# A change to a kernel

A Trainium2 kernel in raw Bass. Each change is traced through the code before it is run; then its result is given, and at the end why.

## The inputs

From the reference program:

~~~python
kernel_name = 'mk_adaln_ffn_d2_seqx_r8_19e266'
~~~

The reference program's inputs, by name, type and shape:

~~~text
x: float32 [16, 128, 128]
fside_BxSxS_0: float32 [16, 128, 128]
itok_B_18_1004: int32 [16]
itok_B_0_2: int32 [16]
L0_cond_Wq: float32 [128, 128]
L0_cond_bq: float32 [128]
L0_cond_Wk: float32 [128, 128]
L0_cond_bk: float32 [128]
L0_cond_Wv: float32 [128, 128]
L0_cond_bv: float32 [128]
L0_cond_Wo: float32 [128, 128]
L0_cond_bo: float32 [128]
L0_cond_b_prev: float32 [1, 1, 128]
L0_cond_b_self: float32 [1, 1, 128]
L0_ffn_gate_w: float32 [128, 24]
L0_ffn_gate_b: float32 [24]
L0_ffn_w1: float32 [24, 128, 512]
L0_ffn_b1: float32 [24, 512]
L0_ffn_w2: float32 [24, 512, 128]
L0_ffn_b2: float32 [24, 128]
L1_cond_W1: float32 [128, 32]
L1_cond_b1: float32 [32]
L1_cond_v: float32 [32]
L1_ffn_gate_w: float32 [8, 128]
L1_ffn_w_gate: float32 [8, 128, 176]
L1_ffn_w_up: float32 [8, 128, 176]
L1_ffn_w_down: float32 [8, 176, 128]
L1_ffn_sw_gate: float32 [128, 352]
L1_ffn_sw_up: float32 [128, 352]
L1_ffn_sw_down: float32 [352, 128]
~~~

## The kernel

This version passes the check below. Parts that the changes do not touch are left out, as marked.

~~~python
from contextlib import ExitStack
import concourse.bass as bass
from concourse import mybir
ALU = mybir.AluOpType
ACT = mybir.ActivationFunctionType
AX_X = mybir.AxisListType.X
F32 = mybir.dt.float32
BF16 = mybir.dt.bfloat16
I32 = mybir.dt.int32
U32 = mybir.dt.uint32
P = 128
B = 16
H = 16
DH = P // H
NG, NJ = 4, 4
SCALE = float(DH) ** -0.5
BIG = 1.0e30
# ... lines 18 to 38 left out
def attention_moe_kernel(nc, a, out, at_dram, ids_dram, ys_dram):
    ctx = ExitStack()
    with ctx:
        def sb(name, shape, dt=F32):
            return ctx.enter_context(nc.sbuf_tensor(name, shape, dt))
        def bank(name):
            return ctx.enter_context(nc.psum_tensor(name, [P, 512], F32))
        def sem(name):
            return ctx.enter_context(nc.semaphore(name))
        banks = [bank(f"bank{i}") for i in range(8)]
        ident = sb("ident", [P, P])
        identb = sb("identb", [P, P], BF16)
        before = sb("before", [P, P], BF16)
        onesb = sb("onesb", [P, P], BF16)
        ind = sb("ind", [P, H])
# ... lines 54 to 57 left out
        region_of = sb("region_of", [P, E0])
        lens_i = sb("lens_i", [P, B], I32)
        lens = sb("lens", [P, B])
        nolen = sb("nolen", [P, B])
        keymask = sb("keymask", [P, B])
# ... lines 63 to 81 left out
        wq, wk, wv, wo = (sb(n, [P, P]) for n in ("wq", "wk", "wv", "wo"))
        cols = sb("cols", [P, 7])
        boB = sb("boB", [P, P])
        gate0 = sb("gate0", [P, E0])
        gate0bB = sb("gate0bB", [P, E0])
# ... lines 87 to 97 left out
        wsd = sb("wsd", [P, len(NSH), P])
        xin = [sb(f"xin{i}", [P, P]) for i in range(2)]
        fin = [sb(f"fin{i}", [P, P]) for i in range(2)]
        xfT = [sb(f"xfT{i}", [P, 2 * P]) for i in range(2)]
        kA = [sb(f"kA{i}", [P, P]) for i in range(2)]
        qb, prod = (sb(n, [P, P]) for n in ("qb", "prod"))
        valid = sb("valid", [P, B, P])
# ... lines 105 to 117 stand in the diff
        pT = [sb(f"pT{i}", [P, NJ * P]) for i in range(2)]
        den, rec = sb("den", [P, H]), sb("rec", [P, H])
        t1, t2 = sb("t1", [P, P]), sb("t2", [P, P])
        att = [sb(f"att{i}", [P, P]) for i in range(2)]
        attT = [sb(f"attT{i}", [P, P]) for i in range(2)]
        aT = [sb(f"aT{i}", [P, P]) for i in range(2)]
        a_all = sb("a_all", [P, B, P])
        lg = sb("lg", [P, E0])
# ... lines 126 to 128 left out
        picked = [sb(f"picked{i}", [P, E0], BF16) for i in range(2)]
        onehot = sb("onehot", [P, B, 2, E0])
        gap = sb("gap", [P, B])
        held = sb("held", [P, E0])
        rank = sb("rank", [P, E0])
# ... lines 134 to 206 left out
        s_in = [sem(f"s_in{i}") for i in range(2)]
        t_in_ps = sem("t_in_ps")
        a_in_ps = sem("a_in_ps")
        y_read = sem("y_read")
        z_in_ps = sem("z_in_ps")
        x_read = sem("x_read")
        x_in_ps = sem("x_in_ps")
        xfT_ready = sem("xfT_ready")
        kqv_in_ps = sem("kqv_in_ps")
        kT_ready = sem("kT_ready")
# ... lines 217 to 228 stand in the diff
        pv_done = sem("pv_done")
        att_ready = sem("att_ready")
        att_in_ps = sem("att_in_ps")
        attT_ready = sem("attT_ready")
        aT_in_ps = sem("aT_in_ps")
        aT_ready = sem("aT_ready")
        a_ready = sem("a_ready")
# ... lines 236 to 239 left out
        picks_ready = sem("picks_ready")
# ... lines 241 to 249 left out
        chain_q = sem("chain_q")
        chain_n = sem("chain_n")
        chain_m = sem("chain_m")
        chain_l = sem("chain_l")
        chain_r = sem("chain_r")
        chain_t = sem("chain_t")
        chain_c = sem("chain_c")
# ... lines 257 to 271 left out
        y_in_ps = sem("y_in_ps")
# ... lines 273 to 284 left out
        wt_in_ps = sem("wt_in_ps")
        silu_done = sem("silu_done")
        h_ready = sem("h_ready")
        out_acc = sem("out_acc")
        ob_ready = sem("ob_ready")
        ob_out = [sem(f"ob_out{i}") for i in range(2)]
# ... lines 291 to 302 stand in the diff
        CHAIN_TYPES = 12
        STEPS = B + 3
        ACT_COND, DVE_COND = 6, 5
        LEAD = 6
        def pipeline(eng, step):
            for i in range(LEAD):
# ... lines 309 to 312 left out
            for i in range(B, STEPS):
                step(i, i % 2, i // 2)
        def known(i):
            return type(i) is int
        def active(i, lag):
            return not known(i) or 0 <= i - lag < B
        def upto(v):
            return min(v, B) if known(v) else v
        def atleast(eng, s, v):
            if not known(v) or v > 0:
                eng.wait_ge(s, v)
# ... lines 324 to 336 left out
        def _(sp):
            def load(i, p, n):
                if known(i) and i >= B:
                    return
                if not known(i) or i >= 2:
                    sp.wait_ge(x_in_ps, i - 1)
                sp.dma_start(xin[p][:, :], a["x"][bass.ds(i, 1)].rearrange("o t d -> (o t) d")).then_inc(s_in[p], 16)
                sp.dma_start(fin[p][:, :], a["fside_BxSxS_0"][bass.ds(i, 1)].rearrange("o t d -> (o t) d")).then_inc(s_in[p], 16)
# ... lines 345 to 347 left out
            for n, ap in enumerate((a["L0_cond_b_prev"].rearrange("a b d -> d (a b)"),
                                    a["L0_cond_b_self"].rearrange("a b d -> d (a b)"),
                                    a["L0_cond_bk"].unsqueeze(1), a["L0_cond_bq"].unsqueeze(1))):
                sp.dma_start(cols[:, n:n + 1], ap).then_inc(w_att, 16)
            sp.dma_start(lens_i[:, :], a["itok_B_18_1004"].unsqueeze(0).broadcast_to([P, B])).then_inc(w_att, 16)
            sp.dma_start(wv[:, :], a["L0_cond_Wv"]).then_inc(w_att, 16)
            load(1, 1, 0)
            sp.dma_start(types_i[:, :], a["itok_B_0_2"].unsqueeze(0).broadcast_to([P, B])).then_inc(w_rest, 16)
            sp.dma_start(wo[:, :], a["L0_cond_Wo"]).then_inc(w_rest, 16)
            sp.dma_start(cols[:, 6:7], a["L0_cond_bv"].unsqueeze(1)).then_inc(w_rest, 16)
            sp.dma_start(cols[:, 4:5], a["L0_cond_bo"].unsqueeze(1)).then_inc(w_rest, 16)
            sp.dma_start(cols[0:A1, 5:6], a["L1_cond_b1"].unsqueeze(1)).then_inc(w_rest, 16)
            for dst, ap, n in ((boB, a["L0_cond_bo"], P), (gate0bB, a["L0_ffn_gate_b"], E0)):
                sp.dma_start(dst[:, :], ap.unsqueeze(0).broadcast_to([P, n])).then_inc(w_rest, 16)
            sp.dma_start(gate0[:, :], a["L0_ffn_gate_w"]).then_inc(w_rest, 16)
# ... lines 363 to 369 left out
            sp.dma_start(vcol[:, :], a["L1_cond_v"].unsqueeze(1)).then_inc(w_l1, 16)
# ... lines 371 to 378 left out
            def store(i):
                sp.wait_ge(a_ready, i - 2)
                sp.dma_start(at_dram[bass.ds(i - 3, 1)].rearrange("o t d -> (o t) d"),
                             a_all[:, bass.ds(i - 3, 1), :].rearrange("p o d -> p (o d)")).then_inc(a_stored, 16)
            def keep_w2(e):
                for k in range(2):
                    sp.dma_start(w2_all[:, bass.ds(e + k, 1), :].rearrange("p o f -> p (o f)"),
                                 a["L0_ffn_w2"][bass.ds(e + k, 1)].rearrange("o p f -> (o p) f")).then_inc(w2_in, 16)
# ... lines 387 to 390 left out
            sp.dma_start(b2_all, a["L0_ffn_b2"].unsqueeze(0).broadcast_to([P, E0, P])).then_inc(biases_in, 16)
# ... lines 392 to 397 left out
            for i in range(B, STEPS):
                store(i)
                for j in range((i - B) * ZERO_TILES, MAX_TILES, (STEPS - B) * ZERO_TILES):
                    sp.dma_start(ys_t[:, j:j + ZERO_TILES, :], zrow[:, :].unsqueeze(1).broadcast_to([P, ZERO_TILES, P])).then_inc(zeroed, 16)
# ... lines 402 to 404 left out
            def load_tile(j, r, wait):
                if wait is not None:
                    sp.wait_ge(gelu_done, C0 * wait)
                e = sp.value_load(table_i[0:1, bass.ds(j, 1)], min_val=0, max_val=E0 - 1)
                sp.dma_start(w1[r][:, :], w1_d[bass.ds(e, 1)].rearrange("o d f -> (o d) f")).then_inc(tile_in[r], 16)
# ... lines 410 to 424 left out
        def _(pool):
# ... lines 426 to 468 left out
            def expand(i, p):
                if not active(i, 0):
                    return
                pool.wait_ge(chain_q, 2 * i + 1)
                atleast(pool, a_in_ps, 4 * (i - 1))
                g.tensor_tensor(qexp[p][:, 0:NJ, :], qb[:, :].unsqueeze(1).broadcast_to([P, NJ, P]),
                                headmask[:, :].unsqueeze(2).broadcast_to([P, NJ, P]), ALU.mult).then_inc(qexp_pool, 1)
# ... lines 476 to 495 left out
            g.indirect_dma_start(tile_ids[:, :], None, ids_dram,
                                 bass.IndirectOffsetOnAxis(ap=tile_list[:, 0:1], axis=0)).then_inc(rows_in, 16)
            def gather_tile(j, r, wait):
                if wait is not None:
                    pool.wait_ge(xT_in_ps, wait)
                g.tensor_copy(row_r[r][:, :], tile_rows[:, bass.ds(j, 1)]).then_inc(copied, 1)
                pool.wait_ge(copied, j + 1)
                carry(pool)
                g.indirect_dma_start(xt[r][:, :], None, at_dram.rearrange("b t d -> (b t) d"),
                                     bass.IndirectOffsetOnAxis(ap=row_r[r][:, 0:1], axis=0)).then_inc(xt_in[r], 16)
# ... lines 506 to 520 left out
            for k in range(NB):
                if k >= 2:
                    mixed(pool, k - 2)
                for t in range(BLK):
                    for s, y in ((0, y1), (1, y2)):
                        n = 2 * (BLK * k + t) + s
                        g.indirect_dma_start(y[k % 2][:, t, :], None, ys_dram,
                                             bass.IndirectOffsetOnAxis(ap=yslot[:, n:n + 1], axis=0)).then_inc(gathered[k % 2], 16)
                if k > 0:
# ... lines 530 to 532 left out
                    pool.wait_ge(a_ready, B)
                    gates = lambda t: t[:, blk].unsqueeze(2).broadcast_to([P, BLK, P])
                    for n, (o, x, y, op) in enumerate(((mix1p, y1[k % 2], gates(g1), ALU.mult), (mix2p, y2[k % 2], gates(g2), ALU.mult),
                                                       (mix1p, mix1p, xr[k % 2][:, :, :], ALU.add), (mix2p, mix2p, a_all[:, blk, :], ALU.add))):
# ... lines 537 to 541 left out
        def _(pe):
            pe.wait_ge(w_att, 16 * 8)
            pe.wait_ge(pool_const, FIRST_CONSTS)
            for n, (w, c) in enumerate(((wk, 0), (wk, 1), (wq, 1))):
                mm_ = pe.matmul(psY[:, n:n + 1], w[:, :], cols[:, c:c + 1], start=True, stop=True)
            mm_.then_inc(cb_in_ps, 1)
            def scores(i, p, pair):
                if not active(i, 1):
                    return
# ... lines 551 to 557 stand in the diff
                        rows = slice(32 * g, 32 * g + 32)
                        m = pe.matmul(psA[half][:, j * P:(j + 1) * P], qexp[1 - p][rows, j, :], kA[1 - p][rows, :], start=True, stop=True)
                        if j == NJ - 1:
                            m.then_inc(a_in_ps, 1)
            def turned_weights(i, p, g):
                if not active(i, 1):
                    return
                pe.wait_ge(exp_done, 4 * (i - 1) + (g + 1))
                atleast(pe, pT_ready, 4 * (i - 1) + (g - 1))
                for j in range(NJ):
                    m = pe.transpose(psT[g % 2][:, j * P:(j + 1) * P], ps[g % 2][:, j, :], ident[:, :])
                m.then_inc(pT_in_ps, 1)
            def weighted_values(i, p, g):
                if not active(i, 1):
# ... lines 572 to 646 stand in the diff
            pe.transpose(psZ[:, 0:E1], gate1[:, :], ident[0:E1, 0:E1]).then_inc(gT_in_ps, 1)
            pe.wait_ge(plan_ready, 1)
            nl = pe.value_load(rounds[0:1, 0:1], min_val=MIN_TILES // RING - 1, max_val=MAX_TILES // RING - 1)
            def transpose_tile(j, r, n):
                pe.wait_ge(xt_in[r], 16 * (n + 1))
                pe.transpose(banks[4 + r % 2][:, 0:P], xt[r][:, :], ident[:, :]).then_inc(xT_in_ps, 1)
# ... lines 653 to 747 left out
                cond(0, n)
            for k in range(NB):
                ffn(k)
        @block.scalar
        def _(act):
            s = nc.scalar
# ... lines 754 to 761 stand in the diff
                act.wait_ge(pT_in_ps, 4 * (i - 1) + (g + 1))
# ... lines 763 to 788 stand in the diff
                    act.wait_ge(shift_ready, i)
# ... lines 790 to 795 stand in the diff
            act.wait_ge(gap_exp, 1)
            s.activation(gelu_warm[:, :], eg[:, 0:1], ACT.Gelu)
            act.wait_ge(plan_ready, 1)
            nl = act.value_load(rounds[0:1, 0:1], min_val=MIN_TILES // RING - 1, max_val=MAX_TILES // RING - 1)
            ys_t = ys_dram.rearrange("(j p) d -> j p d", p=P)
            act.wait_ge(zeroed, 16 * (MAX_TILES // ZERO_TILES))
            def send(j, r):
                act.wait_ge(y_ready, j + 1)
                act.dma_start(ys_t[bass.ds(j, 1)].rearrange("o p d -> (o p) d"), yb[r][:, :]).then_inc(y_out[r], 16)
            def round_of_tiles(n, first):
                for r in ring:
                    j = RING * n + r
                    for c in range(C0):
# ... lines 809 to 812 left out
                        s.activation(hT[r % 2][:, c, :], banks[c][:, 0:P], ACT.Gelu,
                                     bias=w1[r][:, F0 + c:F0 + c + 1]).then_inc(gelu_done, 1)
# ... lines 815 to 821 left out
            def cond(k, stage):
                bp, bd = 7 * k, DVE_COND * k
                if stage == 0:
                    act.wait_ge(c_pe, bp + 1)
                    s.activation(x2T[:, :], pc[:, :], ACT.Identity).then_inc(c_act, 1)
                if stage == 1:
                    act.wait_ge(c_pe, bp + 2)
                    s.activation(th[:, :], pd[0:A1, :], ACT.Tanh, bias=cols[0:A1, 5:6]).then_inc(c_act, 1)
# ... lines 830 to 834 left out
                if stage == 3:
                    act.wait_ge(c_pe, bp + 4)
                    s.activation(pnT[:, :], pd[:, :], ACT.Identity).then_inc(c_act, 1)
                if stage == 4:
                    act.wait_ge(c_pe, bp + 5)
                    atleast(act, out_acc, k - 1)
                    s.activation(plT[k % 2][:, :], pc[:, :], ACT.Identity).then_inc(c_act, 1)
                if stage == 5:
                    act.wait_ge(c_dve, bd + 4)
                    s.activation(e8[:, :, :].rearrange("p b e -> p (b e)"), ls8[:, :, :].rearrange("p b e -> p (b e)"), ACT.Exp).then_inc(c_act, 1)
# ... lines 845 to 857 left out
        def _(dve):
            v = nc.vector
            class Chain:
                def __init__(self, s, per):
                    self.s, self.per, self.k, self.base = s, per, 0, 0
                def start(self, b):
                    self.base, self.k = self.per * b, 0
                def add(self, ins):
                    self.k += 1
                    assert self.k <= self.per
                    ins.then_inc(self.s, 1)
                def link(self, ins):
                    self.add(ins)
                    dve.wait_ge(self.s, self.base + self.k)
                def join(self):
                    dve.wait_ge(self.s, self.base + self.k)
# ... lines 874 to 879 stand in the diff
            dve.wait_ge(cb_in_ps, 1)
            v.tensor_tensor(cbias[:, 0:1], psY[:, 0:1], cols[:, 2:3], ALU.add)
            v.tensor_tensor(cbias[:, 1:2], psY[:, 1:2], cols[:, 2:3], ALU.add)
            v.tensor_tensor(cbias[:, 2:3], psY[:, 2:3], cols[:, 3:4], ALU.add).then_inc(cb_ready, 1)
# ... lines 884 to 890 stand in the diff
            cc.link(v.tensor_reduce(headmask[:, :], ind[:, :].rearrange("p (g j) -> p j g", g=NG), AX_X, ALU.add))
            def types_constants():
                dve.wait_ge(w_rest, 16 * 8)
                cc.link(v.tensor_copy(types[:, :], types_i[:, :]))
                cc.add(v.tensor_tensor(valid[:, 2:, :], iota_k[:, :].unsqueeze(1).broadcast_to([P, B - 2, P]),
                                       lens[:, 2:].unsqueeze(2).broadcast_to([P, B - 2, P]), ALU.is_lt))
                cc.add(v.tensor_scalar(is_pre[:, :], types[:, :], 0.0, None, ALU.is_equal))
                cc.link(v.tensor_scalar(is_post[:, :], types[:, :], 1.0, None, ALU.is_equal))
                cc.link(v.tensor_tensor(tmp_b[:, :], is_pre[:, :], is_post[:, :], ALU.add))
                cc.link(v.tensor_scalar(is_cloze[:, :], tmp_b[:, :], -1.0, 1.0, ALU.mult, ALU.add))
                assert cc.k == CHAIN_TYPES
                cc.add(v.tensor_scalar(tmp_c[:, 0:1], iota_p[:, 0:1], 1.0, None, ALU.add))
                cc.link(v.tensor_scalar(tmp_c[:, 1:2], iota_p[:, 0:1], -1.0, float(P), ALU.mult, ALU.add))
# ... lines 904 to 911 stand in the diff
                view = psA[g % 2][:, :].rearrange("p (j k) -> p j k", j=NJ)
# ... lines 913 to 928 stand in the diff
                        return
                    sl = slotf[:, bass.ds(i - 3, 1), :].rearrange("p o k -> p (o k)")
                    if stage == 0:
                        cr.join()
                        cr.add(v.tensor_tensor(rsel[:, :, :], onehot[:, bass.ds(i - 3, 1), :, :].rearrange("p o k e -> p (o k) e"),
                                               rank[:, :].unsqueeze(1).broadcast_to([P, 2, E0]), ALU.mult))
                    if stage == 1:
                        cr.join()
                        cr.add(v.tensor_reduce(sl, rsel[:, :, :], AX_X, ALU.add))
                    if stage == 2:
                        cr.join()
                        atleast(dve, scattered, 32 * (i - 4))
                        carry(dve)
                        v.tensor_copy(slots[1 - p][:, :], sl).then_inc(slots_ready, 1)
                def pick_stage(stage):
                    if not active(i, 2):
                        return
                    b = i - 2
                    if stage == 0:
                        cl.join()
                        carry(dve)
                        cl.add(v.max(top8[:, :], lg[:, :]))
                    if stage == 1:
                        cl.join()
                        carry(dve)
                        cl.add(v.max_index(topi[:, :], top8[:, :], lg[:, :]))
                    if stage == 2:
                        cl.join()
                        cl.add(v.tensor_copy(topf[:, :], topi[:, 0:2]))
                    if stage == 3:
                        cl.join()
                        oh = onehot[:, bass.ds(b, 1), :, :].rearrange("p o k e -> p (o k) e")
                        cl.add(v.tensor_tensor(oh, iota_e[:, :].unsqueeze(1).broadcast_to([P, 2, E0]),
                                               topf[:, :].unsqueeze(2).broadcast_to([P, 2, E0]), ALU.is_equal))
# ... lines 963 to 1055 stand in the diff
            ct.link(v.tensor_tensor_scan(incl[:, :], ones_e[:, :], ntf[:, :], 0.0, ALU.mult, ALU.add))
            ct.add(v.tensor_tensor(excl[:, :], incl[:, :], ntf[:, :], ALU.subtract))
            ct.link(v.tensor_scalar(below[:, :], incl[:, :], iota_p[:, 0:1], None, ALU.is_le))
            ct.add(v.tensor_reduce(ej[:, :], below[:, :], AX_X, ALU.add))
            ct.link(v.tensor_tensor(under[:, :], below[:, :], incl[:, :], ALU.mult))
            ct.link(v.tensor_reduce(tj[:, :], under[:, :], AX_X, ALU.max))
            ct.link(v.tensor_tensor(tj[:, :], iota_p[:, :], tj[:, :], ALU.subtract))
            ct.link(v.scalar_tensor_tensor(out=tj[:, :], in0=ej[:, :], scalar=float(RUNS), in1=tj[:, :], op0=ALU.mult, op1=ALU.add))
# ... lines 1064 to 1083 left out
            v.tensor_copy(tile_rows[:, :], psX[:, 0:P]).then_inc(rows_ready, 1)
# ... lines 1085 to 1123 left out
            def cond(k, stage):
# ... lines 1125 to 1128 left out
                if stage == 0 and k == 0:
# ... lines 1130 to 1141 left out
                    dve.wait_ge(a_ready, B)
                    v.tensor_tensor(x2[:, blk, :], mix2[:, :, :], a_all[:, blk, :], ALU.add).then_inc(x2_first, 1)
                    v.engine_nop().then_inc(c_dve, 1)
                if stage == 1:
                    dve.wait_ge(c_pe, bp + 3)
                    cx.link(v.tensor_tensor(ms[:, :, :], pc[:, :].rearrange("p (b l) -> p b l", b=BLK), poolbias[:, blk, :], ALU.add))
                    v.tensor_reduce(nm[:, :], ms[:, :, :], AX_X, ALU.max, negate=True).then_inc(c_dve, 1)
                if stage == 2:
# ... lines 1150 to 1152 left out
                    v.tensor_tensor(pn[:, :, :], pe_[:, :, :], rs_[:, :].unsqueeze(2).broadcast_to([P, BLK, P]), ALU.mult).then_inc(c_dve, 1)
                if stage == 3:
# ... lines 1155 to 1157 left out
                    v.tensor_tensor(ls8[:, :, :], l8[:, :, :], nl8[:, :].unsqueeze(2).broadcast_to([P, BLK, E1]), ALU.subtract).then_inc(c_dve, 1)
# ... lines 1159 to 1193 left out
            def ffn(k):
                for c in range(NC1):
# ... lines 1196 to 1200 left out
                    if c < NE:
                        atleast(dve, h_ready, n)
                        cf[0] += 1
                        v.tensor_tensor(hu[:, :], sg[n % 2][:, :], banks[2 + n % 2][:, :], ALU.mult).then_inc(chain_h, 1)
                        dve.wait_ge(chain_h, cf[0])
                        dve.wait_ge(wt_in_ps, NE * k + c + 1)
                        v.tensor_tensor(h1[:, c, :], hu[:, :], banks[4][:, :], ALU.mult).then_inc(h_ready, 1)
                    else:
                        v.tensor_tensor(h1[0:m, c, :], sg[n % 2][0:m, :], banks[2 + n % 2][0:m, :], ALU.mult).then_inc(h_ready, 1)
# ... lines 1210 to 1246 left out
~~~

## The check

Each version is built for the chip and then run in the instruction-level simulator with its race detector on. The run must end, and the outputs must be finite and agree with the reference within bounds. A version can fail by a data race, a semaphore race, a deadlock, NaN or inf, wrong values, a read of memory that it has not written, or a refusal by the build. The simulator fills memory that was never written with NaN and refuses most reads of bytes that still belong to an earlier tile.

## Change 1, to the kernel above

~~~diff
--- before.py
+++ after.py
@@ -105,13 +105,14 @@
         cself, cdiff = sb("cself", [P, 1]), sb("cdiff", [P, 1])
         qexp = [sb(f"qexp{i}", [P, H, P]) for i in range(2)]
         ones_h = sb("ones_h", [P, H, 1])
-        v9 = [sb(f"v9{i}", [P, H, DH + 1]) for i in range(2)]
+        v32 = [t[:, NJ:2 * NJ, :].rearrange("p j (a c) -> p (j a) c", c=32) for t in qexp]
+        oT = qexp[0][:, 2 * NJ:3 * NJ, :].rearrange("p g q -> p (g q)")
         vs = [sb(f"vs{i}", [P, P]) for i in range(2)]
         mx = sb("mx", [P, H])
         mm = sb("mm", [P, H])
-        top = sb("top", [P, H])
+        ntop = sb("ntop", [P, H])
         sm = sb("sm", [P, H])
-        selfs = [sb(f"selfs{i}", [P, H]) for i in range(2)]
+        nself = [sb(f"nself{i}", [P, H]) for i in range(2)]
         y_token = sb("y_token", [P, 1])
         ws = [sb(f"ws{i}", [P, H]) for i in range(2)]
         ps = [sb(f"ps{i}", [P, NJ, P]) for i in range(2)]
@@ -217,12 +218,14 @@
         kA_ready = sem("kA_ready")
         prod_ready = sem("prod_ready")
         qexp_pool = sem("qexp_pool")
-        self_in_ps = sem("self_in_ps")
-        self_read = sem("self_read")
         v_ready = sem("v_ready")
         shift_ready = sem("shift_ready")
         ws_ready = sem("ws_ready")
         sub_done = sem("sub_done")
+        top_ready = sem("top_ready")
+        oT_ready = sem("oT_ready")
+        o_in_ps = sem("o_in_ps")
+        v_zeroed = sem("v_zeroed")
         exp_done = sem("exp_done")
         pT_in_ps = sem("pT_in_ps")
         pT_ready = sem("pT_ready")
@@ -291,12 +294,12 @@
         psT = banks[0:2]
         psA = banks[2:4]
         psY, psZ, psX, psO = banks[4:8]
-        ps_ks, ps_q, ps_v, ps_vs = (psY[:, i * P:(i + 1) * P] for i in range(4))
+        ps_ks, ps_q, ps_k = (psY[:, i * P:(i + 1) * P] for i in range(3))
         ps_a, ps_rank, ps_tot = psY[:, 0:128], psY[:, 128:152], psY[:, 152:176]
         ps_lg = psY[:, 176:200]
-        ps_k, ps_aT = psZ[:, 0:P], psZ[:, P:2 * P]
-        ps_xf, ps_att = psX[:, 0:256], psX[:, 256:384]
-        ps_self = psX[:, 384:400]
+        ps_self = psY[:, 200:216]
+        ps_v, ps_vs = psZ[:, 0:P], psZ[:, P:2 * P]
+        ps_xf, ps_att, ps_aT = psX[:, 0:256], psX[:, 256:384], psX[:, 384:512]
         FIRST_CONSTS = 8
         CONSTS = 18
         ALL_CONSTS = CONSTS + 10
@@ -551,7 +554,7 @@
                 if pair == 0:
                     pe.wait_ge(kA_ready, i)
                     pe.wait_ge(qexp_pool, i)
-                atleast(pe, sub_done, 4 * (i - 1) + 2 * pair)
+                atleast(pe, exp_done, 4 * (i - 1) + 2 * pair)
                 for j in range(NJ):
                     for half in range(2):
                         g = 2 * pair + half
@@ -572,75 +575,82 @@
                     return
                 pe.wait_ge(pT_ready, 4 * (i - 1) + (g + 1))
                 if g == 0:
+                    pe.wait_ge(v_ready, i)
                     atleast(pe, att_ready, i - 1)
                 for j in range(NJ):
-                    h = NJ * g + j
-                    m = pe.matmul(psO[:, h * (DH + 1):(h + 1) * (DH + 1)], pT[g % 2][:, j * P:(j + 1) * P],
-                                  v9[1 - p][:, h, :], start=True, stop=True)
+                    m = pe.matmul(psO[32 * j:32 * (j + 1), g * P:(g + 1) * P], v32[1 - p][:, NJ * g + j, :],
+                                  pT[g % 2][:, j * P:(j + 1) * P], start=True, stop=True)
                 m.then_inc(pv_done, 1)
+            def results_back(i):
+                if not active(i, 2):
+                    return
+                pe.wait_ge(oT_ready, i - 1)
+                w = NJ * (DH + 1)
+                for g in range(NG):
+                    m = pe.matmul(psO[:, g * w:(g + 1) * w], oT[:, g * P:(g + 1) * P],
+                                  ident[:, :].rearrange("p (j c) -> p j c", j=NJ)[:, :, 0:DH + 1], start=True, stop=True)
+                m.then_inc(o_in_ps, 1)
             def step(i, p, n):
                 if known(i) and i == 2:
                     pe.wait_ge(w_rest, 16 * 8)
                 if known(i) and i == 3:
                     pe.wait_ge(pool_const, CONSTS)
                 scores(i, p, 0)
-                if active(i, 0) or active(i, 2):
-                    atleast(pe, self_read, upto(i))
-                    if active(i, 0):
-                        pe.wait_ge(s_in[p], 32 * (n + 1))
-                        m = pe.transpose(ps_xf[:, 0:P], xin[p][:, :], ident[:, :])
-                        m = pe.transpose(ps_xf[:, P:2 * P], fin[p][:, :], ident[:, :])
-                    if active(i, 2):
-                        pe.wait_ge(att_ready, i - 1)
-                        m = pe.transpose(ps_att, att[p][:, :], ident[:, :])
-                    m.then_inc(x_in_ps, 1)
-                if active(i, 2):
-                    pe.wait_ge(x_read, i + 1)
-                    pe.wait_ge(kA_ready, upto(i))
-                    pe.matmul(ps_aT, wo[:, :], attT[p][:, :], start=True, stop=True).then_inc(aT_in_ps, 1)
+                results_back(i)
+                if active(i, 0):
+                    atleast(pe, aT_ready, i - 2)
+                    pe.wait_ge(s_in[p], 32 * (n + 1))
+                    pe.transpose(ps_xf[:, 0:P], xin[p][:, :], ident[:, :])
+                    pe.transpose(ps_xf[:, P:2 * P], fin[p][:, :], ident[:, :]).then_inc(x_in_ps, 1)
                 turned_weights(i, p, 0)
-                if active(i, 2) or active(i, 3):
-                    pe.wait_ge(v_ready, upto(i))
-                    atleast(pe, y_read, i - 2)
-                    if active(i, 2):
-                        pe.wait_ge(aT_ready, i - 1)
-                        m = pe.matmul(ps_a, attT[p][:, :], wo[:, :], start=True, stop=True)
-                        m = pe.matmul(ps_lg, aT[p][:, :], gate0[:, :], start=True, stop=True)
-                    if active(i, 3):
-                        pe.wait_ge(picks_ready, i - 2)
-                        pe.matmul(ps_rank, before[:, :], picked[1 - p][:, :], start=True, stop=True)
-                        m = pe.matmul(ps_tot, onesb[:, :], picked[1 - p][:, :], start=True, stop=True)
-                    m.then_inc(y_in_ps, 1)
-                scores(i, p, 1)
-                weighted_values(i, p, 0)
-                turned_weights(i, p, 1)
-                weighted_values(i, p, 1)
-                turned_weights(i, p, 2)
                 if active(i, 0):
                     if known(i) and i == 0:
                         pe.wait_ge(cb_ready, 1)
                     pe.wait_ge(x_read, i + 1)
-                    if known(i) and i == 1:
-                        pe.wait_ge(v_ready, i)
-                        pe.wait_ge(kA_ready, i)
-                    atleast(pe, y_read, i - 1)
+                    atleast(pe, y_read, i)
+                    atleast(pe, v_ready, i)
                     pe.matmul(ps_q, wq[:, :], xfT[p][:, P:2 * P], start=True, stop=True)
                     pe.matmul(ps_ks, wk[:, :], xfT[p][:, P:2 * P], start=True, stop=True)
+                    pe.matmul(ps_k, wk[:, :], xfT[p][:, 0:P], start=True, stop=True).then_inc(kqv_in_ps, 1)
                     pe.matmul(ps_v, xfT[p][:, 0:P], wv[:, :], start=True, stop=True)
-                    pe.matmul(ps_vs, xfT[p][:, P:2 * P], wv[:, :], start=True, stop=True).then_inc(kqv_in_ps, 1)
-                    atleast(pe, aT_ready, i - 1)
-                    pe.matmul(ps_k, wk[:, :], xfT[p][:, 0:P], start=True, stop=True).then_inc(z_in_ps, 1)
+                    pe.matmul(ps_vs, xfT[p][:, P:2 * P], wv[:, :], start=True, stop=True).then_inc(z_in_ps, 1)
+                turned_weights(i, p, 1)
+                scores(i, p, 1)
+                if active(i, 2):
+                    pe.wait_ge(att_ready, i - 1)
+                    if not active(i, 0):
+                        pe.wait_ge(aT_ready, i - 2)
+                    pe.transpose(ps_att, att[p][:, :], ident[:, :]).then_inc(att_in_ps, 1)
+                weighted_values(i, p, 0)
+                if active(i, 2):
+                    pe.wait_ge(attT_ready, i - 1)
+                    pe.matmul(ps_aT, wo[:, :], attT[p][:, :], start=True, stop=True).then_inc(aT_in_ps, 1)
+                weighted_values(i, p, 1)
+                turned_weights(i, p, 2)
+                if active(i, 0):
+                    pe.wait_ge(kA_ready, i + 1)
+                    pe.wait_ge(prod_ready, i + 1)
+                else:
+                    pe.wait_ge(y_read, i)
+                if active(i, 2):
+                    pe.wait_ge(aT_ready, i - 1)
+                    pe.matmul(ps_a, attT[p][:, :], wo[:, :], start=True, stop=True)
+                    m = pe.matmul(ps_lg, aT[p][:, :], gate0[:, :], start=True, stop=True)
+                if active(i, 3):
+                    pe.wait_ge(picks_ready, i - 2)
+                    pe.matmul(ps_rank, before[:, :], picked[1 - p][:, :], start=True, stop=True)
+                    m = pe.matmul(ps_tot, onesb[:, :], picked[1 - p][:, :], start=True, stop=True)
+                if active(i, 0):
+                    m = pe.matmul(ps_self, prod[:, :], ind[:, :], start=True, stop=True)
+                m.then_inc(y_in_ps, 1)
+                weighted_values(i, p, 2)
                 turned_weights(i, p, 3)
-                weighted_values(i, p, 2)
-                if active(i, 0):
-                    pe.wait_ge(prod_ready, i + 1)
-                    pe.matmul(ps_self, prod[:, :], ind[:, :], start=True, stop=True).then_inc(self_in_ps, 1)
                 weighted_values(i, p, 3)
             pipeline(pe, step)
             pe.wait_ge(table_ready, 1)
-            pe.wait_ge(y_read, STEPS - 2)
+            pe.wait_ge(y_read, STEPS)
             pe.transpose(psY[0:1, 0:P], table[:, 0:1], ident[:, :]).then_inc(table_in_ps, 1)
-            pe.wait_ge(x_read, STEPS - 1)
+            pe.wait_ge(aT_ready, B)
             pe.wait_ge(rows_in, 16)
             pe.transpose(psX[:, 0:P], tile_ids[:, :], ident[:, :]).then_inc(rows_in_ps, 1)
             pe.wait_ge(w_l1, 16 * 11)
@@ -754,8 +764,16 @@
             def weights(i, p, g):
                 if not active(i, 1):
                     return
-                act.wait_ge(sub_done, 4 * (i - 1) + (g + 1))
-                s.activation(ps[g % 2][:, :, :], ps[g % 2][:, :, :], ACT.Exp).then_inc(exp_done, 1)
+                if g % 2 == 0:
+                    act.wait_ge(sub_done, 2 * (i - 1) + (g // 2 + 1))
+                    s.activation(ps[0][:, :, :], ps[0][:, :, :], ACT.Exp).then_inc(exp_done, 1)
+                else:
+                    act.wait_ge(top_ready, 2 * (i - 1) + (g // 2 + 1))
+                    atleast(act, pT_in_ps, 4 * (i - 1) + (g - 1))
+                    for j in range(NJ):
+                        h = NJ * g + j
+                        m = s.activation(ps[1][:, j, :], psA[1][:, j * P:(j + 1) * P], ACT.Exp, bias=ntop[:, h:h + 1])
+                    m.then_inc(exp_done, 1)
             def keep_turned(i, p, g):
                 if not active(i, 1):
                     return
@@ -763,26 +781,35 @@
                 atleast(act, pv_done, 4 * (i - 1) + (g - 1))
                 s.activation(pT[g % 2][:, :], psT[g % 2][:, :], ACT.Identity).then_inc(pT_ready, 1)
             def step(i, p, n):
-                if active(i, 0) or active(i, 2):
+                if active(i, 0):
                     act.wait_ge(x_in_ps, i + 1)
-                    if active(i, 0):
-                        atleast(act, kqv_in_ps, i - 1)
-                        atleast(act, z_in_ps, i - 1)
-                        m = s.activation(xfT[p][:, :], ps_xf, ACT.Identity)
+                    atleast(act, kqv_in_ps, i - 1)
+                    atleast(act, z_in_ps, i - 1)
+                    s.activation(xfT[p][:, :], ps_xf, ACT.Identity).then_inc(x_read, 1)
+                weights(i, p, 0)
+                keep_turned(i, p, 0)
+                if active(i, 0):
+                    if known(i) and i == 0:
+                        act.wait_ge(v_zeroed, 2)
+                    act.wait_ge(z_in_ps, i + 1)
+                    atleast(act, att_ready, i - 1)
+                    atleast(act, pv_done, 4 * (i - 1))
+                    s.activation(vs[p][:, :], ps_vs, ACT.Identity)
+                    km = keymask[:, bass.ds(i, 1)]
+                    s.activation(v32[p][:, :, 0:DH], ps_v.rearrange("p (h d) -> p h d", h=H), ACT.Identity, scale=km)
+                    s.activation(v32[p][:, :, DH:DH + 1], ones_h[:, :, :], ACT.Identity, scale=km).then_inc(v_ready, 1)
+                weights(i, p, 1)
+                keep_turned(i, p, 1)
+                if active(i, 2):
                     if known(i) and i == 2:
                         act.wait_ge(w_rest, 16 * 8)
-                    if active(i, 2):
-                        atleast(act, y_in_ps, i - 3)
-                        m = s.activation(attT[p][:, :], ps_att, ACT.Identity, bias=cols[:, 6:7])
-                    m.then_inc(x_read, 1)
-                weights(i, p, 0)
+                    act.wait_ge(att_in_ps, i - 1)
+                    atleast(act, y_in_ps, i - 1)
+                    s.activation(attT[p][:, :], ps_att, ACT.Identity, bias=cols[:, 6:7]).then_inc(attT_ready, 1)
+                weights(i, p, 2)
                 if active(i, 2):
                     act.wait_ge(aT_in_ps, i - 1)
                     s.activation(aT[p][:, :], ps_aT, ACT.Identity, bias=cols[:, 4:5]).then_inc(aT_ready, 1)
-                keep_turned(i, p, 0)
-                weights(i, p, 1)
-                keep_turned(i, p, 1)
-                weights(i, p, 2)
                 keep_turned(i, p, 2)
                 weights(i, p, 3)
                 if active(i, 1):
@@ -790,6 +817,10 @@
                     atleast(act, att_ready, i - 2)
                     s.activation(ws[1 - p][:, :], sm[:, :], ACT.Exp).then_inc(ws_ready, 1)
                 keep_turned(i, p, 3)
+                if active(i, 1):
+                    act.wait_ge(pv_done, 4 * i)
+                    atleast(act, o_in_ps, i - 1)
+                    s.activation(oT, psO[:, :], ACT.Identity).then_inc(oT_ready, 1)
             pipeline(act, step)
             act.wait_ge(chain_l, 6 * B)
             s.activation(eg[:, :], gap[:, :], ACT.Exp).then_inc(gap_exp, 1)
@@ -874,6 +905,8 @@
             cc = Chain(chain_c, 25)
             cc.start(0)
             v.memset(ones_h[:, :, :], 1.0).then_inc(dve_const, 1)
+            for t in v32:
+                v.memset(t[:, :, :], 0.0).then_inc(v_zeroed, 1)
             dve.wait_ge(dve_const, 1)
             dve.wait_ge(w_att, 16 * 8)
             dve.wait_ge(pool_const, FIRST_CONSTS)
@@ -884,7 +917,7 @@
             dve.wait_ge(cb_ready, 1)
             cc.add(v.tensor_tensor(cdiff[:, :], cbias[:, 1:2], cbias[:, 0:1], ALU.subtract))
             cc.link(v.tensor_copy(lens[:, :], lens_i[:, :]))
-            cc.add(v.tensor_scalar(nolen[:, :], lens[:, :], 1.0, -BIG, ALU.is_lt, ALU.mult))
+            cc.add(v.tensor_scalar(nolen[:, :], lens[:, :], 1.0, BIG, ALU.is_lt, ALU.mult))
             cc.add(v.tensor_scalar(keymask[:, :], lens[:, :], iota_p[:, 0:1], None, ALU.is_gt))
             cc.add(v.tensor_tensor(valid[:, 0:2, :], iota_k[:, :].unsqueeze(1).broadcast_to([P, 2, P]),
                                    lens[:, 0:2].unsqueeze(2).broadcast_to([P, 2, P]), ALU.is_lt))
@@ -904,8 +937,8 @@
                 cc.link(v.tensor_scalar(count[:, :], is_cloze[:, :], float(P - 1), None, ALU.mult))
                 cc.link(v.scalar_tensor_tensor(out=count[:, :], in0=is_pre[:, :], scalar=tmp_c[:, 0:1], in1=count[:, :], op0=ALU.mult, op1=ALU.add))
                 cc.link(v.scalar_tensor_tensor(out=count[:, :], in0=is_post[:, :], scalar=tmp_c[:, 1:2], in1=count[:, :], op0=ALU.mult, op1=ALU.add))
-            cq, cn, cm, cl, cr = (Chain(x, y) for x, y in ((chain_q, 2), (chain_n, 4), (chain_m, 9), (chain_l, 6), (chain_r, 4)))
-            def below_maximum(i, p, g, between=None):
+            cq, cn, cm, cl, cr = (Chain(x, y) for x, y in ((chain_q, 2), (chain_n, 4), (chain_m, 7), (chain_l, 6), (chain_r, 5)))
+            def below_maximum(i, p, g):
                 if not active(i, 1):
                     return
                 hs = slice(NJ * g, NJ * (g + 1))
@@ -913,16 +946,16 @@
                 if g == 0:
                     cm.start(i - 1)
                 dve.wait_ge(a_in_ps, 4 * (i - 1) + (g + 1))
-                cm.add(v.tensor_reduce(mx[:, hs], view, AX_X, ALU.max))
-                if between is not None:
-                    between(0)
-                cm.join()
-                cm.add(v.tensor_tensor(top[:, hs], mx[:, hs], selfs[1 - p][:, hs], ALU.max))
-                if between is not None:
-                    between(1)
-                cm.join()
-                atleast(dve, pT_in_ps, 4 * (i - 1) + (g - 1))
-                v.tensor_tensor(ps[g % 2][:, :, :], view, top[:, hs].unsqueeze(2).broadcast_to([P, NJ, P]), ALU.subtract).then_inc(sub_done, 1)
+                if g > 1:
+                    dve.wait_ge(exp_done, 4 * (i - 1) + g)
+                cm.link(v.tensor_reduce(mx[:, hs], view, AX_X, ALU.max, negate=True))
+                least = (ntop[:, hs], mx[:, hs], nself[1 - p][:, hs], ALU.min)
+                if g % 2 == 1:
+                    v.tensor_tensor(*least).then_inc(top_ready, 1)
+                else:
+                    cm.link(v.tensor_tensor(*least))
+                    atleast(dve, pT_in_ps, 4 * (i - 1) + (g - 1))
+                    v.tensor_tensor(ps[0][:, :, :], view, ntop[:, hs].unsqueeze(2).broadcast_to([P, NJ, P]), ALU.add).then_inc(sub_done, 1)
             def step(i, p, n):
                 def slot_stage(stage):
                     if not active(i, 3):
@@ -963,93 +996,84 @@
                         cl.add(v.tensor_tensor(gap[:, bass.ds(b, 1)], top8[:, 1:2], top8[:, 0:1], ALU.subtract))
                     if stage == 4:
                         cl.join()
-                        atleast(dve, y_in_ps, i - 2)
+                        atleast(dve, y_in_ps, i)
                         v.tensor_tensor(picked[p][:, :], onehot[:, bass.ds(b, 1), 0, :].rearrange("p o e -> p (o e)"),
                                         onehot[:, bass.ds(b, 1), 1, :].rearrange("p o e -> p (o e)"), ALU.add).then_inc(picks_ready, 1)
                 if known(i) and i == 1:
                     types_constants()
                     dve.wait_ge(pool_const, CONSTS)
                 below_maximum(i, p, 0)
+                if active(i, 2):
+                    cn.start(i - 2)
+                    dve.wait_ge(ws_ready, i - 1)
+                    dve.wait_ge(v_ready, i - 1)
+                    wb = ws[p][:, :].unsqueeze(2).broadcast_to([P, H, DH])
+                    hd = lambda t: t[:, :].rearrange("p (h d) -> p h d", h=H)
+                    cn.add(v.tensor_tensor(hd(t1), hd(vs[p]), wb, ALU.mult))
+                    dve.wait_ge(o_in_ps, i - 1)
+                    o = psO[:, 0:H * (DH + 1)].rearrange("p (h d) -> p h d", h=H)
+                    cn.add(v.tensor_tensor(den[:, :], o[:, :, DH:DH + 1].rearrange("p h o -> p (h o)"), ws[p][:, :], ALU.add))
+                    cn.join()
+                    cn.add(v.tensor_tensor(hd(t2), hd(t1), o[:, :, 0:DH], ALU.add))
+                    cn.link(v.reciprocal(rec[:, :], den[:, :]))
+                    atleast(dve, att_in_ps, i - 3)
+                    v.tensor_tensor(hd(att[p]), hd(t2), rec[:, :].unsqueeze(2).broadcast_to([P, H, DH]), ALU.mult).then_inc(att_ready, 1)
                 below_maximum(i, p, 1)
-                if active(i, 2) or active(i, 3):
-                    dve.wait_ge(y_in_ps, i - 1)
-                if active(i, 2):
-                    cl.start(i - 2)
-                    v.tensor_tensor(a_all[:, bass.ds(i - 2, 1), :].rearrange("p o d -> p (o d)"), ps_a, boB[:, :], ALU.add).then_inc(a_ready, 1)
-                    cl.add(v.tensor_tensor(lg[:, :], ps_lg, gate0bB[:, :], ALU.add))
-                    if not active(i, 3):
-                        v.tensor_copy(y_token[:, :], ps_lg[:, 0:1]).then_inc(y_read, 1)
-                if active(i, 3):
-                    cr.start(i - 3)
-                    atleast(dve, y_read, i - 2)
-                    cr.add(v.tensor_tensor(rank[:, :], ps_rank, held[:, :], ALU.add))
-                    v.tensor_tensor(held[:, :], ps_tot, held[:, :], ALU.add).then_inc(y_read, 1)
-                    cr.join()
-                    cr.add(v.tensor_tensor(rank[:, :], rank[:, :], region_of[:, :], ALU.add))
-                if active(i, 1):
-                    below_maximum(i, p, 2, slot_stage)
-                else:
-                    slot_stage(0)
-                    slot_stage(1)
-                slot_stage(2)
-                below_maximum(i, p, 3)
-                if active(i, 1):
-                    cm.link(v.scalar_tensor_tensor(out=mm[:, :], in0=mx[:, :], scalar=nolen[:, bass.ds(i - 1, 1)], in1=selfs[1 - p][:, :],
-                                                   op0=ALU.add, op1=ALU.max))
-                    atleast(dve, ws_ready, i - 1)
-                    v.tensor_tensor(sm[:, :], selfs[1 - p][:, :], mm[:, :], ALU.subtract).then_inc(shift_ready, 1)
                 if active(i, 0):
                     cq.start(i)
                     dve.wait_ge(kqv_in_ps, i + 1)
                     atleast(dve, qexp_pool, i)
                     cq.add(v.tensor_scalar(qb[:, :], ps_q, cbias[:, 2:3], None, ALU.add))
-                pick_stage(0)
-                if active(i, 0):
-                    dve.wait_ge(z_in_ps, i + 1)
                     cq.add(v.tensor_tensor(cself[:, :], cdiff[:, :], ps_k[:, 0:1], ALU.subtract))
+                    atleast(dve, a_in_ps, 4 * (i - 1))
                     v.scalar_tensor_tensor(out=kA[p][:, :], in0=ps_k, scalar=ps_k[:, 0:1],
                                            in1=valid[:, bass.ds(i, 1), :].rearrange("p o k -> p (o k)"),
                                            op0=ALU.subtract, op1=ALU.mult).then_inc(kA_ready, 1)
-                pick_stage(1)
-                if active(i, 0):
                     cq.join()
+                    atleast(dve, y_in_ps, i)
                     v.scalar_tensor_tensor(out=prod[:, :], in0=ps_ks, scalar=cself[:, 0:1], in1=qb[:, :],
                                            op0=ALU.add, op1=ALU.mult).then_inc(prod_ready, 1)
+                below_maximum(i, p, 2)
+                below_maximum(i, p, 3)
+                dve.wait_ge(y_in_ps, i + 1)
+                if active(i, 2):
+                    cl.start(i - 2)
+                    v.tensor_tensor(a_all[:, bass.ds(i - 2, 1), :].rearrange("p o d -> p (o d)"), ps_a, boB[:, :], ALU.add).then_inc(a_ready, 1)
+                    cl.add(v.tensor_tensor(lg[:, :], ps_lg, gate0bB[:, :], ALU.add))
+                if active(i, 3):
+                    cr.start(i - 3)
+                    cr.join()
+                    cr.add(v.tensor_tensor(rank[:, :], ps_rank, held[:, :], ALU.add))
+                    cr.add(v.tensor_tensor(held[:, :], ps_tot, held[:, :], ALU.add))
+                if active(i, 0):
+                    v.tensor_scalar(nself[p][:, :], ps_self, -1.0, None, ALU.mult).then_inc(y_read, 1)
+                else:
+                    v.tensor_copy(y_token[:, :], ps_self[:, 0:1]).then_inc(y_read, 1)
+                if active(i, 3):
+                    cr.join()
+                    cr.add(v.tensor_tensor(rank[:, :], rank[:, :], region_of[:, :], ALU.add))
+                if active(i, 1):
+                    cm.link(v.scalar_tensor_tensor(out=mm[:, :], in0=mx[:, :], scalar=nolen[:, bass.ds(i - 1, 1)], in1=nself[1 - p][:, :],
+                                                   op0=ALU.add, op1=ALU.min))
+                pick_stage(0)
+                slot_stage(0)
+                if active(i, 1):
+                    atleast(dve, ws_ready, i - 1)
+                    v.tensor_tensor(sm[:, :], mm[:, :], nself[1 - p][:, :], ALU.subtract).then_inc(shift_ready, 1)
+                pick_stage(1)
+                slot_stage(1)
                 pick_stage(2)
-                if active(i, 0):
-                    atleast(dve, pv_done, 4 * (i - 1))
-                    km = keymask[:, bass.ds(i, 1)]
-                    v.tensor_scalar(v9[p][:, :, 0:DH], ps_v.rearrange("p (h d) -> p h d", h=H), km, None, ALU.mult)
+                slot_stage(2)
                 pick_stage(3)
                 if active(i, 0):
-                    v.tensor_scalar(v9[p][:, :, DH:DH + 1], ones_h[:, :, :], km, None, ALU.mult)
-                    v.tensor_scalar(vs[p][:, :], ps_vs, 1.0, None, ALU.mult).then_inc(v_ready, 1)
-                    dve.wait_ge(self_in_ps, i + 1)
-                    v.tensor_copy(selfs[p][:, :], ps_self).then_inc(self_read, 1)
-                    dve.wait_ge(self_read, i + 1)
+                    dve.wait_ge(y_read, i + 1)
                 pick_stage(4)
-                if active(i, 1):
-                    cn.start(i - 1)
-                    dve.wait_ge(ws_ready, i)
-                    dve.wait_ge(v_ready, i)
-                    wb = ws[1 - p][:, :].unsqueeze(2).broadcast_to([P, H, DH])
-                    hd = lambda t: t[:, :].rearrange("p (h d) -> p h d", h=H)
-                    cn.add(v.tensor_tensor(hd(t1), hd(vs[1 - p]), wb, ALU.mult))
-                    dve.wait_ge(pv_done, 4 * i)
-                    o = psO[:, 0:H * (DH + 1)].rearrange("p (h d) -> p h d", h=H)
-                    cn.add(v.tensor_tensor(den[:, :], o[:, :, DH:DH + 1].rearrange("p h o -> p (h o)"), ws[1 - p][:, :], ALU.add))
-                    cn.join()
-                    cn.add(v.tensor_tensor(hd(t2), hd(t1), o[:, :, 0:DH], ALU.add))
-                    cn.link(v.reciprocal(rec[:, :], den[:, :]))
-                    atleast(dve, x_in_ps, i)
-                    v.tensor_tensor(hd(att[1 - p]), hd(t2), rec[:, :].unsqueeze(2).broadcast_to([P, H, DH]), ALU.mult).then_inc(att_ready, 1)
             pipeline(dve, step)
             ct = Chain(chain_t, 40)
             ct.start(0)
             cr.start(B - 1)
-            cr.k = 4
+            cr.k = 5
             cr.join()
-            dve.wait_ge(y_read, STEPS - 2)
             ct.link(v.tensor_scalar(nti[:, :], held[:, :], float(P - 1), None, ALU.add))
             ct.link(v.tensor_scalar(nti[:, :], nti[:, :], 7, None, ALU.arith_shift_right))
             ct.link(v.tensor_copy(ntf[:, :], nti[:, :]))
~~~

### Trace

1. The diff in order.
 - Buffers: `v9` goes. `v32` is a view of `qexp[i][:, 4:8, :]`, and `oT` a view of `qexp[0][:, 8:12, :]`. `top` and `selfs` become `ntop` and `nself`.
 - Semaphores: `self_in_ps` and `self_read` go. `top_ready`, `oT_ready`, `o_in_ps` and `v_zeroed` arrive.
 - PSUM: `ps_k` and `ps_self` move to psY, `ps_v` and `ps_vs` to psZ, `ps_aT` to psX.
 - PE: scores wait on `exp_done`. Weighted values produce a transposed psO. `results_back` and the step order are new.
 - ACT: biased Exp for odd g, the `vs`/`v32` writes with `scale=km`, the `attT` move, and the `oT` copy.
 - DVE: two memsets of `v32`, the sign of `nolen`, chain sizes cm 7 and cr 5, a new `below_maximum`, attention results one step later, and a new step order.
 - Tail waits become `y_read` STEPS and `aT_ready` B.

2. Views. `qexp` is [P,16,128]. The printed `expand` writes only slots 0:4. `v32` takes slots 4:8 (512 elements = 16 heads x 32), and `oT` slots 8:12 (512 columns). These are disjoint. Whether an unprinted line uses slots 4 and up is not visible.

3. psO arithmetic. `psO[32 * j:32 * (j + 1), g * P:(g + 1) * P]` has M = 32 and N = 128, so four g fill 512 columns. In `results_back`, w = 36 and ident picks rows 32j+c with c<9, so out[q, 36g+9j+c] is head 4g+j. The DVE view `(h d)` with d = 9 matches. Columns 9..31 of each head are zero from the memsets, so no NaN reaches the identity product.

4. psO order. At step i, `results_back` waits `oT_ready` >= i-1. Step i-1 gives the (i-1)th increment, after `pv_done` 4(i-1). Weighted values at g = 0 wait `att_ready` i-1, which comes after DVE's reads of `o`. ACT rewrites `oT` only after `o_in_ps` i-1. At i=2 the values are 1, 1 and 1, and at i=17 the `oT_ready` value of `results_back` is 16, with PE inactive afterwards. Ordered.

5. psX. At step i, xf is written after `aT_ready` i-2, the last psX read of step i-1. The att transpose follows `x_read` i+1, or `aT_ready` i-2 at i=16,17. The `ps_aT` matmul waits `attT_ready` i-1. No two engines meet in that bank.

6. psY and psZ. The projections wait `y_read` i and `v_ready` i. Then `ps_a`, `ps_lg`, `ps_rank` and `ps_self` wait `kA_ready` and `prod_ready` i+1. DVE reads after `y_in_ps` i+1 and increments `y_read` once per step, 19 in all, which meets STEPS = 19. ACT reads psZ after `z_in_ps` i+1. The bank sharing closes.

7. psA. Bank 2 (even g): DVE's add precedes `sub_done`, which precedes Exp. Bank 3 (odd g): DVE's reduce precedes `top_ready`, then ACT reads it. Scores of pair 1 wait `exp_done` 4(i-1)+2, and pair 0 waits 4(i-1). Both readers have finished by then. `ntop` rows of g=1 are rewritten only after the next step's `a_in_ps`, itself after `exp_done` 4i.

8. Chains. cm: g0 adds 2, g1 1, g2 2, g3 1, mm 1 = 7. cn: t1, den, t2, rec = 4. cr: rank, held, rank, rsel, reduce = 5, and the tail's `cr.k = 5` agrees. cq = 2. The cc count is unchanged, so `CHAIN_TYPES` stays 12.

9. Could the new order deadlock at a middle step, i=5? PE: scores 0, results_back (oT_ready 4, from step 4), xf, turned 0 (exp 17), projections, turned 1 (exp 18). ACT needs `z_in_ps` 6 and `att_ready` 4 before exp 18. PE has issued the former, and DVE gives the latter before `below_maximum(1)`. ACT's `attT` needs the att transpose, issued after scores 1, whose wait is exp 18. `aT` follows weighted values 0. `shift_ready` 5 needs `y_in_ps` 6, which needs turned 2 (exp 19) and `aT_ready` 4, both issued on ACT before the `sm` Exp. No cycle.

10. WAR on `v32` and `vs`. `atleast(act, pv_done, 4 * (i - 1))` covers item i-2's matmuls in the same slot, and `att_ready` i-1 covers the `vs` read. For `ws[1-p]`, `att_ready` i-2 covers item i-3.

11. Inputs of the moved ACT writes at i=0. `ones_h` is written by DVE before the two `v_zeroed` memsets on the same queue, and ACT waits `v_zeroed` 2. The Trainium skill describes VectorE's queue as strict FIFO. It warns that same-engine dependent reads need a semaphore, but here the reader waits on a later completion, and DVE's own `dve_const` wait follows the memsets. This is weaker than the next point and is not counted.

12. `keymask`: `km = keymask[:, bass.ds(i, 1)]` is now read by ACT as `scale=km`. Its only printed writer is DVE's `cc.add(v.tensor_scalar(keymask[:, :], lens...))`, which increments `chain_c`. Which wait orders ACT behind it at i=0? ACT's waits up to there are `x_in_ps` 1, `v_zeroed` 2 and `z_in_ps` 1. `weights(0)` and `keep_turned(0)` are inactive, and all four `atleast` calls have value <= 0.

13. Follow each back.
 - `v_zeroed` 2 is reached before DVE even waits `w_att`, well ahead of `keymask`.
 - `x_in_ps` 1 comes from PE after `s_in`, with `aT_ready` -2 skipped.
 - `z_in_ps` 1 comes from PE after `x_read` 1 and `cb_ready` 1, with `y_read` 0 and `v_ready` 0 skipped.
 - `cb_ready` is incremented by the third `cbias` add. After it DVE still runs `cdiff`, `lens`, `nolen` and then `keymask`.
 PE's preamble waits only `w_att` and `pool_const`. `kA_ready` and `prod_ready`, which would carry the order, are waited on later in PE's step, after `z_in_ps` is incremented.

14. So DVE's write of `keymask` and ACT's step-0 read have no happens-before path. In the removed code the reader was DVE itself (`v.tensor_scalar(v9...)`), behind linked constants on the same engine. The hunk moved the read but brought only a wait for the zeroing. Step 1 on ACT is different: `weights(1, p, 0)` waits `sub_done` 1, which DVE increments after the constants, so only trip 0 is exposed.

15. Would timing hide it? The five projection matmuls run while DVE does four small ops, so the value is probably right. The race detector concerns itself with order, and none exists. The ACT block's printed lines leave no preamble in which a `chain_c` wait could stand.

16. Weighing. PSUM sharing, counts, chains and progress all hold in the printed lines. The unordered `keymask` read at step 0 is present on every schedule and is met first. The forecast is a data race on `keymask` between VectorE and ScalarE. A refused read of memory not yet written would need the read actually to win, which is less likely.

Verdict before the run: it fails with a data race (chance of passing: 17 in 100).

### Result

The version failed with a data race.

~~~text
RaceCondition: Single-core race (core 0)
READ(keymask) without proper synchronization with prior op WRITE(keymask) which is DVE instruction #10, but this READ is only synchronized with DVE instructions through #6.
Prior Instruction I-3778 : DVE TensorScalarPtr out=[dt.float32@keymask_set:[[16, 128], [1, 16]]] in=[dt.float32@lens_set:[[16, 128], [1, 16]], dt.float32@iota_p_set:[[1, 128], [1, 1]]] op0=AluOpType.is_gt reverse0=False op1=AluOpType.bypass reverse1=False apply_transpose=False is_tensor_scalar_addr=False is_scalar_tensor_tensor=False is_tensor_tensor_scan=False negate_second_output=False  update:S[chain_c]++1
Current Instruction I-2913 : ACT Activation out=[dt.float32@qexp0_set+512:[[2048, 128], [32, 16], [1, 8]]] in=[dt.float32@bank5_set:[[512, 128], [1, 128]], 0, dt.float32@keymask_set:[[16, 128], [1, 1]], 0] func=ActivationFunctionType.Identity 
~~~

## Trying a fix

Steps 12 to 14 found this. DVE instruction #10 is the `keymask` write and #6 the third `cbias` add behind `cb_ready`. ACT can wait for a `chain_c` count: `keymask` is the chain's fourth increment and `headmask`, which is linked, the sixth, so a count of 6 covers `keymask`.

~~~diff
--- before.py
+++ after.py
@@ -792,4 +792,5 @@
                     if known(i) and i == 0:
                         act.wait_ge(v_zeroed, 2)
+                        act.wait_ge(chain_c, 6)
                     act.wait_ge(z_in_ps, i + 1)
                     atleast(act, att_ready, i - 1)
~~~

The first six `chain_c` increments are `cdiff`, `lens`, `nolen`, `keymask`, `valid` and `headmask`. DVE itself waits for 6 before it issues the seventh, so later increments follow the counted ones. ACT's wait depends on no ACT output, so it adds no cycle, and one wait covers all later `keymask` reads. `ones_h` is already behind `v_zeroed`. The remaining risk is a second race, or a clash in left-out lines, that this first fault hid. Chance of passing: 77 in 100.

The patched version passed the check.

The run confirms that ACT's wait on `chain_c` orders its `keymask` reads and that no further fault shows in the simulator; the patched version was not run on a chip. It cures the race. The count 6 also takes in `valid` and `headmask`, which these ACT writes do not read. The change is kept whole, and the printed lines show no other place to mend.

## Why change 1 failed

The rule comes from the Trainium skill's architecture page: engines run in parallel, and only semaphores order them. Before the change DVE itself read `keymask`, after the `headmask` `cc.link` had waited past its write, so no wait by ACT was needed. On a chip ACT could take an unset `keymask` as scale. How often it would lose is not run, but the hazard is real.

The trace in hindsight. The forecast was right, and by the true cause. Steps 12 to 14 decided it: they listed ACT's waits at trip 0 and followed each back to its source. Four steps are loosely worded: in step 1 only the `v32` writes carry `scale=km`, not the `vs` write; in step 4 "PE inactive afterwards" fits `results_back` and the weighted values, while PE still computes `ps_rank` and `ps_tot` at i=18; in step 7 the `ntop` "rows" of g=1 are columns, `ntop[:, hs]`; and in step 13 the two `v_zeroed` memsets are issued before DVE's `w_att` wait, but no wait of DVE makes their increments arrive before it. None of these changes the forecast. Recounted and correct: chains cm 7, cr 5, cn 4; `y_read` 19; exp values 17, 18 and 19 at i=5.

Step 2 rested partly on lines left out, and said so; the patched version keeps the same `qexp` views and passed, so the checker found no unordered overlap there. Its run also bears out, in the simulator, the progress argument of step 9 and the bank sharing of steps 5 to 7. Step 11's doubt about `ones_h` was not counted as a fault, and the patch adds nothing aimed at it.

To carry over. When a read of a setup constant moves to another engine, trace that engine's waits on the first trip back to the exact writing instruction; a wait for a neighbouring setup write, such as the zeroing here, may stop short of it.
